# Rescheduling the shared transpose bank and the evacuation copies across TensorE, ScalarE and VectorE in the CIN tower

A Trainium2 kernel in raw Bass, reviewed for correctness before it was run.

## The reference

~~~python
import numpy as np
import jax
import jax.numpy as jnp
def _softmax(x, axis=-1):
    return jax.nn.softmax(x, axis=axis)
def _gelu(x):
    return jax.nn.gelu(x, approximate=True)
def _silu(x):
    return jax.nn.silu(x)
def _sigmoid(x):
    return jax.nn.sigmoid(x)
def _layernorm(x, axis=-1, eps=1e-05):
    m = jnp.mean(x, axis=axis, keepdims=True)
    v = jnp.var(x, axis=axis, keepdims=True)
    return (x - m) / jnp.sqrt(v + eps)
def _scatter_add(tgt, idx, src, axis=0):
    return tgt.at[idx].add(src)
def _segment_sum(src, seg, n):
    return jax.ops.segment_sum(src, seg, n)
kernel_name = 'mk_dlrm_tower_d1_rec_r8_f91a1b'
def setup_inputs(seed: int=0):
    np.random.seed(seed)
    _w = jnp.asarray
    def _rec_inputs():
        import jax
        import jax.numpy as jnp
        _tk = jax.random.key(seed)
        dense_ctx = jax.random.normal(jax.random.fold_in(_tk, 190), (2048, 16), jnp.float32)
        ids = jnp.stack([jax.random.randint(jax.random.fold_in(_tk, 200 + f), (2048,), 0, v, jnp.int32) for f, v in enumerate([1000, 1000, 125000, 12500, 12500, 1000, 125000, 12500, 125000, 12500, 1000, 1250, 125000, 125000, 1000, 12500, 125000, 1000, 1250, 1250, 125000, 125000, 12500, 12500, 1000, 1000, 125000, 1250, 125000, 125000, 12500, 12500, 1000, 125000, 1000, 125000, 12500, 1000, 12500])], axis=1)
        tbl_0 = 0.05 * jax.random.normal(jax.random.fold_in(_tk, 500 + 0), (1000, 16), jnp.float32)
        tbl_1 = 0.05 * jax.random.normal(jax.random.fold_in(_tk, 500 + 1), (1000, 16), jnp.float32)
        tbl_2 = 0.05 * jax.random.normal(jax.random.fold_in(_tk, 500 + 2), (125000, 16), jnp.float32)
        tbl_3 = 0.05 * jax.random.normal(jax.random.fold_in(_tk, 500 + 3), (12500, 16), jnp.float32)
        tbl_4 = 0.05 * jax.random.normal(jax.random.fold_in(_tk, 500 + 4), (12500, 16), jnp.float32)
        tbl_5 = 0.05 * jax.random.normal(jax.random.fold_in(_tk, 500 + 5), (1000, 16), jnp.float32)
        tbl_6 = 0.05 * jax.random.normal(jax.random.fold_in(_tk, 500 + 6), (125000, 16), jnp.float32)
        tbl_7 = 0.05 * jax.random.normal(jax.random.fold_in(_tk, 500 + 7), (12500, 16), jnp.float32)
        tbl_8 = 0.05 * jax.random.normal(jax.random.fold_in(_tk, 500 + 8), (125000, 16), jnp.float32)
        tbl_9 = 0.05 * jax.random.normal(jax.random.fold_in(_tk, 500 + 9), (12500, 16), jnp.float32)
        tbl_10 = 0.05 * jax.random.normal(jax.random.fold_in(_tk, 500 + 10), (1000, 16), jnp.float32)
        tbl_11 = 0.05 * jax.random.normal(jax.random.fold_in(_tk, 500 + 11), (1250, 16), jnp.float32)
        tbl_12 = 0.05 * jax.random.normal(jax.random.fold_in(_tk, 500 + 12), (125000, 16), jnp.float32)
        tbl_13 = 0.05 * jax.random.normal(jax.random.fold_in(_tk, 500 + 13), (125000, 16), jnp.float32)
        tbl_14 = 0.05 * jax.random.normal(jax.random.fold_in(_tk, 500 + 14), (1000, 16), jnp.float32)
        tbl_15 = 0.05 * jax.random.normal(jax.random.fold_in(_tk, 500 + 15), (12500, 16), jnp.float32)
        tbl_16 = 0.05 * jax.random.normal(jax.random.fold_in(_tk, 500 + 16), (125000, 16), jnp.float32)
        tbl_17 = 0.05 * jax.random.normal(jax.random.fold_in(_tk, 500 + 17), (1000, 16), jnp.float32)
        tbl_18 = 0.05 * jax.random.normal(jax.random.fold_in(_tk, 500 + 18), (1250, 16), jnp.float32)
        tbl_19 = 0.05 * jax.random.normal(jax.random.fold_in(_tk, 500 + 19), (1250, 16), jnp.float32)
        tbl_20 = 0.05 * jax.random.normal(jax.random.fold_in(_tk, 500 + 20), (125000, 16), jnp.float32)
        tbl_21 = 0.05 * jax.random.normal(jax.random.fold_in(_tk, 500 + 21), (125000, 16), jnp.float32)
        tbl_22 = 0.05 * jax.random.normal(jax.random.fold_in(_tk, 500 + 22), (12500, 16), jnp.float32)
        tbl_23 = 0.05 * jax.random.normal(jax.random.fold_in(_tk, 500 + 23), (12500, 16), jnp.float32)
        tbl_24 = 0.05 * jax.random.normal(jax.random.fold_in(_tk, 500 + 24), (1000, 16), jnp.float32)
        tbl_25 = 0.05 * jax.random.normal(jax.random.fold_in(_tk, 500 + 25), (1000, 16), jnp.float32)
        tbl_26 = 0.05 * jax.random.normal(jax.random.fold_in(_tk, 500 + 26), (125000, 16), jnp.float32)
        tbl_27 = 0.05 * jax.random.normal(jax.random.fold_in(_tk, 500 + 27), (1250, 16), jnp.float32)
        tbl_28 = 0.05 * jax.random.normal(jax.random.fold_in(_tk, 500 + 28), (125000, 16), jnp.float32)
        tbl_29 = 0.05 * jax.random.normal(jax.random.fold_in(_tk, 500 + 29), (125000, 16), jnp.float32)
        tbl_30 = 0.05 * jax.random.normal(jax.random.fold_in(_tk, 500 + 30), (12500, 16), jnp.float32)
        tbl_31 = 0.05 * jax.random.normal(jax.random.fold_in(_tk, 500 + 31), (12500, 16), jnp.float32)
        tbl_32 = 0.05 * jax.random.normal(jax.random.fold_in(_tk, 500 + 32), (1000, 16), jnp.float32)
        tbl_33 = 0.05 * jax.random.normal(jax.random.fold_in(_tk, 500 + 33), (125000, 16), jnp.float32)
        tbl_34 = 0.05 * jax.random.normal(jax.random.fold_in(_tk, 500 + 34), (1000, 16), jnp.float32)
        tbl_35 = 0.05 * jax.random.normal(jax.random.fold_in(_tk, 500 + 35), (125000, 16), jnp.float32)
        tbl_36 = 0.05 * jax.random.normal(jax.random.fold_in(_tk, 500 + 36), (12500, 16), jnp.float32)
        tbl_37 = 0.05 * jax.random.normal(jax.random.fold_in(_tk, 500 + 37), (1000, 16), jnp.float32)
        tbl_38 = 0.05 * jax.random.normal(jax.random.fold_in(_tk, 500 + 38), (12500, 16), jnp.float32)
        _rk = jax.random.fold_in(_tk, 7)
        W_top1 = 0.0606339 * jax.random.normal(jax.random.fold_in(_tk, 801), (272, 512), jnp.float32)
        W_top2 = 0.0441942 * jax.random.normal(jax.random.fold_in(_tk, 802), (512, 256), jnp.float32)
        W_top3 = 0.0625 * jax.random.normal(jax.random.fold_in(_tk, 803), (256, 1), jnp.float32)
        b_top1 = jnp.zeros((512,), jnp.float32)
        b_top2 = jnp.zeros((256,), jnp.float32)
        return (dense_ctx, ids, tbl_0, tbl_1, tbl_2, tbl_3, tbl_4, tbl_5, tbl_6, tbl_7, tbl_8, tbl_9, tbl_10, tbl_11, tbl_12, tbl_13, tbl_14, tbl_15, tbl_16, tbl_17, tbl_18, tbl_19, tbl_20, tbl_21, tbl_22, tbl_23, tbl_24, tbl_25, tbl_26, tbl_27, tbl_28, tbl_29, tbl_30, tbl_31, tbl_32, tbl_33, tbl_34, tbl_35, tbl_36, tbl_37, tbl_38, W_top1, b_top1, W_top2, b_top2, W_top3)
    dense_ctx, ids, tbl_0, tbl_1, tbl_2, tbl_3, tbl_4, tbl_5, tbl_6, tbl_7, tbl_8, tbl_9, tbl_10, tbl_11, tbl_12, tbl_13, tbl_14, tbl_15, tbl_16, tbl_17, tbl_18, tbl_19, tbl_20, tbl_21, tbl_22, tbl_23, tbl_24, tbl_25, tbl_26, tbl_27, tbl_28, tbl_29, tbl_30, tbl_31, tbl_32, tbl_33, tbl_34, tbl_35, tbl_36, tbl_37, tbl_38, W_top1, b_top1, W_top2, b_top2, W_top3 = _rec_inputs()
    def _L0_rec_setup():
        import jax, jax.numpy as jnp
        import numpy as np
        NUM_FIELD = 39
        CIN_SIZE = [128, 128]
        EMBED_DIM = 16
        BATCH = 256
        key = jax.random.key(seed)
        k1, k2, k3 = jax.random.split(key, 3)
        x_emb = jax.random.normal(k1, (BATCH, NUM_FIELD, EMBED_DIM), dtype=jnp.float32)
        W0 = jax.random.normal(k2, (CIN_SIZE[0], NUM_FIELD * NUM_FIELD), dtype=jnp.float32) * 0.02
        W1 = jax.random.normal(k3, (CIN_SIZE[1], CIN_SIZE[0] * NUM_FIELD), dtype=jnp.float32) * 0.02
        return {'x_emb': x_emb, 'W0': W0, 'W1': W1}
    _L0_rec_all = _L0_rec_setup()
    _L0_rec_in = {k: v for k, v in _L0_rec_all.items() if k in ('W0', 'W1')}
    del _L0_rec_all
    return {'dense_ctx': dense_ctx, 'ids': ids, 'tbl_0': tbl_0, 'tbl_1': tbl_1, 'tbl_2': tbl_2, 'tbl_3': tbl_3, 'tbl_4': tbl_4, 'tbl_5': tbl_5, 'tbl_6': tbl_6, 'tbl_7': tbl_7, 'tbl_8': tbl_8, 'tbl_9': tbl_9, 'tbl_10': tbl_10, 'tbl_11': tbl_11, 'tbl_12': tbl_12, 'tbl_13': tbl_13, 'tbl_14': tbl_14, 'tbl_15': tbl_15, 'tbl_16': tbl_16, 'tbl_17': tbl_17, 'tbl_18': tbl_18, 'tbl_19': tbl_19, 'tbl_20': tbl_20, 'tbl_21': tbl_21, 'tbl_22': tbl_22, 'tbl_23': tbl_23, 'tbl_24': tbl_24, 'tbl_25': tbl_25, 'tbl_26': tbl_26, 'tbl_27': tbl_27, 'tbl_28': tbl_28, 'tbl_29': tbl_29, 'tbl_30': tbl_30, 'tbl_31': tbl_31, 'tbl_32': tbl_32, 'tbl_33': tbl_33, 'tbl_34': tbl_34, 'tbl_35': tbl_35, 'tbl_36': tbl_36, 'tbl_37': tbl_37, 'tbl_38': tbl_38, 'W_top1': W_top1, 'b_top1': b_top1, 'W_top2': W_top2, 'b_top2': b_top2, 'W_top3': W_top3, 'L0_rec_W0': _L0_rec_in['W0'], 'L0_rec_W1': _L0_rec_in['W1']}
def reference(dense_ctx, ids, tbl_0, tbl_1, tbl_2, tbl_3, tbl_4, tbl_5, tbl_6, tbl_7, tbl_8, tbl_9, tbl_10, tbl_11, tbl_12, tbl_13, tbl_14, tbl_15, tbl_16, tbl_17, tbl_18, tbl_19, tbl_20, tbl_21, tbl_22, tbl_23, tbl_24, tbl_25, tbl_26, tbl_27, tbl_28, tbl_29, tbl_30, tbl_31, tbl_32, tbl_33, tbl_34, tbl_35, tbl_36, tbl_37, tbl_38, W_top1, b_top1, W_top2, b_top2, W_top3, L0_rec_W0, L0_rec_W1):
    import jax
    import jax.numpy as jnp
    def _L0_rec_ref(x_emb, W0, W1):
        import jax, jax.numpy as jnp
        import numpy as np
        NUM_FIELD = 39
        CIN_SIZE = [128, 128]
        EMBED_DIM = 16
        BATCH = 256
        B, F, D = x_emb.shape
        x = x_emb
        outs = []
        for W in (W0, W1):
            last = x.shape[1]
            inter = (x[:, :, None, :] * x_emb[:, None, :, :]).reshape(B, last * F, D)
            x = jnp.einsum('bid,hi->bhd', inter, W)
            outs.append(x.sum(axis=-1))
        return jnp.concatenate(outs, axis=-1)
    e = jnp.stack([tbl_0[ids[:, 0]], tbl_1[ids[:, 1]], tbl_2[ids[:, 2]], tbl_3[ids[:, 3]], tbl_4[ids[:, 4]], tbl_5[ids[:, 5]], tbl_6[ids[:, 6]], tbl_7[ids[:, 7]], tbl_8[ids[:, 8]], tbl_9[ids[:, 9]], tbl_10[ids[:, 10]], tbl_11[ids[:, 11]], tbl_12[ids[:, 12]], tbl_13[ids[:, 13]], tbl_14[ids[:, 14]], tbl_15[ids[:, 15]], tbl_16[ids[:, 16]], tbl_17[ids[:, 17]], tbl_18[ids[:, 18]], tbl_19[ids[:, 19]], tbl_20[ids[:, 20]], tbl_21[ids[:, 21]], tbl_22[ids[:, 22]], tbl_23[ids[:, 23]], tbl_24[ids[:, 24]], tbl_25[ids[:, 25]], tbl_26[ids[:, 26]], tbl_27[ids[:, 27]], tbl_28[ids[:, 28]], tbl_29[ids[:, 29]], tbl_30[ids[:, 30]], tbl_31[ids[:, 31]], tbl_32[ids[:, 32]], tbl_33[ids[:, 33]], tbl_34[ids[:, 34]], tbl_35[ids[:, 35]], tbl_36[ids[:, 36]], tbl_37[ids[:, 37]], tbl_38[ids[:, 38]]], axis=1)
    z = _L0_rec_ref(e, L0_rec_W0, L0_rec_W1)
    z = z.reshape(z.shape[0], -1)
    h = jnp.concatenate([z, dense_ctx], axis=1)
    h = jnp.maximum(h @ W_top1 + b_top1, 0.0)
    h = jnp.maximum(h @ W_top2 + b_top2, 0.0)
    y = h @ W_top3
    return y
_drawn_inputs = setup_inputs
def setup_inputs(seed=0):
    import zlib
    import numpy as np
    out = dict(_drawn_inputs(seed))
    spreads = {'b_top1': (0.0, 0.1), 'b_top2': (0.0, 0.1)}
    factors = {'tbl_0': 8.0,
     'tbl_1': 8.0,
     'tbl_2': 8.0,
     'tbl_3': 8.0,
     'tbl_4': 8.0,
     'tbl_5': 8.0,
     'tbl_6': 8.0,
     'tbl_7': 8.0,
     'tbl_8': 8.0,
     'tbl_9': 8.0,
     'tbl_10': 8.0,
     'tbl_11': 8.0,
     'tbl_12': 8.0,
     'tbl_13': 8.0,
     'tbl_14': 8.0,
     'tbl_15': 8.0,
     'tbl_16': 8.0,
     'tbl_17': 8.0,
     'tbl_18': 8.0,
     'tbl_19': 8.0,
     'tbl_20': 8.0,
     'tbl_21': 8.0,
     'tbl_22': 8.0,
     'tbl_23': 8.0,
     'tbl_24': 8.0,
     'tbl_25': 8.0,
     'tbl_26': 8.0,
     'tbl_27': 8.0,
     'tbl_28': 8.0,
     'tbl_29': 8.0,
     'tbl_30': 8.0,
     'tbl_31': 8.0,
     'tbl_32': 8.0,
     'tbl_33': 8.0,
     'tbl_34': 8.0,
     'tbl_35': 8.0,
     'tbl_36': 8.0,
     'tbl_37': 8.0,
     'tbl_38': 8.0,
     'L0_rec_W1': 8.0}
    for name, (base, spread) in spreads.items():
        noise = np.random.default_rng([zlib.crc32(name.encode()), seed]).standard_normal(out[name].shape)
        drawn = base * np.exp(spread * noise) if base else spread * noise
        out[name] = jnp.asarray(drawn.astype(out[name].dtype))
    for name, factor in factors.items():
        out[name] = (out[name] * factor).astype(out[name].dtype)
    return out
~~~

## The kernel before

This version passed the check below.

~~~python
import numpy as np
import concourse.bass as bass
from concourse import mybir
from contextlib import ExitStack
F = 39
D = 16
B = 2048
H = 128
SHIFTS = (F + 1) // 2
PER_TILE = 3
KT = -(-SHIFTS // PER_TILE)
ROWS = PER_TILE * F
TB = 128
TILES = B // TB
CB = 32
COLS = CB * D
CPT = TB // CB
TPI = 2
CPI = CPT * TPI
NB = TB * TPI
ITERS = B // NB
Q = COLS // 128
QB = CB // Q
FO = F + 1
ET = 4
DPB = D // ET
H1, H2 = 512, 256
M1, M2 = H1 // 128, H2 // 128
EC = 2
MLP1_STEPS = ((6, 0), (6, 1), (6, 2), (6, 4), (6, 5), (6, 6))
MLP2_STEPS = ((7, 1), (7, 2), (7, 3), (7, 4))
MLP3_STEP = (7, 6)
LO_RING = 2
RING = 4
REPS = KT + 1
REP_BANKS = 3
LAYER1 = (KT + 1, 6 * KT - 2)
def after(engine, semaphore, value):
    if isinstance(value, int) and value <= 0:
        return
    engine.wait_ge(semaphore, value)
def rows_of(k):
    return min(PER_TILE, SHIFTS - k * PER_TILE) * F
def fields_at(c, k):
    first, last = LAYER1
    n, steps = c * KT + k - first, last - first + 1
    return range(F * n // steps, F * (n + 1) // steps) if 0 <= n < steps else range(0)
def rep_bank(c, item):
    n = c * REPS + item
    return n % REP_BANKS if n + 1 < CPI * REPS else (n - 2) % REP_BANKS
def rep_before(c, item):
    bank, back = rep_bank(c, item), 0
    while True:
        item -= 1
        if item < 0:
            item, c, back = KT, (c - 1) % CPI, back + 1
        if rep_bank(c, item) == bank:
            return back, item
def chunk_after(it, c):
    return (it, c + 1) if c + 1 < CPI else (it + 1, 0)
def chunk_before(it, c):
    return (it, c - 1) if c else (it - 1, CPI - 1)
def cin_tower(nc, dense_t, ids, tables, w_top1, b_top1, w_top2, b_top2, w_top3, w0, w1,
              select, identity, out):
    f32, f32r, i32 = mybir.dt.float32, mybir.dt.float32r, mybir.dt.int32
    ALU = mybir.AluOpType
    ACT = mybir.ActivationFunctionType
    ctx = ExitStack()
    with ctx:
        def sb(name, shape, dt=f32):
            return ctx.enter_context(nc.sbuf_tensor(name, shape, dt))
        def ps(name, shape, dt=f32):
            return ctx.enter_context(nc.psum_tensor(name, shape, dt))
        def sem(name):
            return ctx.enter_context(nc.semaphore(name))
        SELECTED = ROWS + SHIFTS * F + 2 * FO
        select_r = sb("select_r", [2 * F, SELECTED], f32r)
        ident = sb("ident", [128, 128])
        w0_hi = sb("w0_hi", [ROWS, KT, H], f32r)
        w0_lo = sb("w0_lo", [ROWS, KT, H], f32r)
        w1T = sb("w1T", [H, F, H])
        wt1_cin = sb("wt1_cin", [128, 2, H1])
        wt1_dense = sb("wt1_dense", [D, H1])
        wt2 = sb("wt2", [128, M1, H2])
        wt3 = sb("wt3", [128, M2])
        bias1 = sb("bias1", [128, M1])
        bias2 = sb("bias2", [128, M2])
        ids_sb = [sb(f"ids_sb{n}", [128, F], i32) for n in range(2)]
        e_rows = [sb(f"e_rows{n}", [128, F * D]) for n in range(2)]
        e_parts = sb("e_parts", [128, D, 2, F])
        eT = [sb(f"eT{n}", [2 * F, TB, D], f32r) for n in range(2)]
        e3 = [sb(f"e3_{n}", [ROWS, COLS]) for n in range(2)]
        products = sb("products", [ROWS, RING, COLS])
        product_hi = sb("product_hi", [ROWS, RING, COLS], f32r)
        product_lo = sb("product_lo", [ROWS, LO_RING, COLS], f32r)
        x1 = sb("x1", [H, COLS])
        x1T_hi = sb("x1T_hi", [128, Q, H], f32r)
        x1T_lo = sb("x1T_lo", [128, Q, H], f32r)
        e_cols = sb("e_cols", [128, Q, 2, FO], f32r)
        e_diag = [sb(f"e_diag{n}", [128, QB, Q, 2, FO], f32r) for n in range(2)]
        G = sb("G", [H, FO, 2 * NB])
        staging = G[:, :, :].rearrange("p f b -> p (f b)")
        w0_both = staging[0:ROWS, 0:2 * KT * H].rearrange("p (a k h) -> p a k h", a=2, k=KT)
        w0_sum = w0_both[:, 0, :, :]
        select_f = staging[0:2 * F, 2 * KT * H:2 * KT * H + SELECTED]
        z2 = sb("z2", [H, NB])
        dense_now = sb("dense_now", [D, NB])
        h1 = sb("h1", [128, M1, NB])
        h2 = sb("h2", [128, M2, NB])
        y = sb("y", [1, NB])
        rep_ps = [ps(f"rep_ps{n}", [128, COLS]) for n in range(REP_BANKS)]
        x1_ps = ps("x1_ps", [H, COLS])
        aux_ps = ps("aux_ps", [128, 512])
        g_ps = [ps(f"g_ps{n}", [128, QB * FO]) for n in range(2)]
        mlp_ps = ps("mlp_ps", [128, 2, NB])
        consts_loaded = sem("consts_loaded")
        w0_loaded = sem("w0_loaded")
        w1_loaded = sem("w1_loaded")
        dense_loaded = sem("dense_loaded")
        mlp_loaded = sem("mlp_loaded")
        select_ready = sem("select_ready")
        w0_step = sem("w0_step")
        w0_split = sem("w0_split")
        ids_loaded = [sem(f"ids_loaded{n}") for n in range(2)]
        gathered = [sem(f"gathered{n}") for n in range(2)]
        tiles_begun = sem("tiles_begun")
        e_hi_ready = sem("e_hi_ready")
        split_done = sem("split_done")
        eT_in_ps = sem("eT_in_ps")
        eT_ready = sem("eT_ready")
        e3_in_ps = sem("e3_in_ps")
        e3_ready = sem("e3_ready")
        rep_in_ps = sem("rep_in_ps")
        product_ready = sem("product_ready")
        hi_ready = sem("hi_ready")
        lo_ready = sem("lo_ready")
        contracted = sem("contracted")
        x1_ready = sem("x1_ready")
        e_in_ps = sem("e_in_ps")
        e_cols_ready = sem("e_cols_ready")
        e_diag_ready = sem("e_diag_ready")
        x1T_in_ps = sem("x1T_in_ps")
        x1T_hi_ready = sem("x1T_hi_ready")
        x1T_lo_ready = sem("x1T_lo_ready")
        g_in_ps = sem("g_in_ps")
        e_diag_free = sem("e_diag_free")
        g_ready = sem("g_ready")
        z2_in_ps = sem("z2_in_ps")
        z2_ready = sem("z2_ready")
        h1_in_ps = sem("h1_in_ps")
        h1_ready = sem("h1_ready")
        h2_in_ps = sem("h2_in_ps")
        h2_ready = sem("h2_ready")
        y_in_ps = sem("y_in_ps")
        y_ready = sem("y_ready")
        y_stored = sem("y_stored")
        block = ctx.enter_context(nc.Block())
        @block.sync
        def _(sp):
            for slot in range(TPI):
                sp.dma_start(ids_sb[slot][:, :], ids[slot * TB:(slot + 1) * TB, :]).then_inc(ids_loaded[slot], 16)
            sp.dma_start(ident[:, :], identity).then_inc(consts_loaded, 16)
            sp.dma_start(select_f, select).then_inc(consts_loaded, 16)
            sp.dma_start(w0_both, w0).then_inc(w0_loaded, 16)
            sp.dma_start(w1T[:, :, :], w1).then_inc(w1_loaded, 16)
            sp.dma_start(wt1_cin[:, :, :], w_top1[0:2 * H, :].rearrange("(k p) n -> p k n", p=128)).then_inc(mlp_loaded, 16)
            sp.dma_start(wt1_dense[:, :], w_top1[2 * H:2 * H + D, :]).then_inc(mlp_loaded, 16)
            sp.dma_start(wt2[:, :, :], w_top2.rearrange("(k p) n -> p k n", p=128)).then_inc(mlp_loaded, 16)
            sp.dma_start(wt3[:, :], w_top3).then_inc(mlp_loaded, 16)
            sp.dma_start(bias1[:, :], b_top1).then_inc(mlp_loaded, 16)
            sp.dma_start(bias2[:, :], b_top2).then_inc(mlp_loaded, 16)
            def spread(it, c):
                g = it * CPI + c
                sp.wait_ge(e_cols_ready, g + 1)
                sp.wait_ge(e_diag_free, g + 1)
                for b in range(QB):
                    sp.dma_start(e_diag[c % 2][b * D:(b + 1) * D, b, :, :, :].rearrange("p q a f -> p (q a f)").bitcast(f32),
                                 e_cols[b * D:(b + 1) * D, :, :, :].rearrange("p q a f -> p (q a f)").bitcast(f32)).then_inc(e_diag_ready, 16)
            def load_dense(it):
                after(sp, h1_in_ps, 2 * it)
                sp.dma_start(dense_now[:, :], dense_t[:, bass.ds(it * NB, NB)]).then_inc(dense_loaded, 16)
            def body(it, first=False, final=False):
                for c in range(CPI):
                    spread(it, c)
                    if c == 2 and not first:
                        load_dense(it - 1)
                    if c % CPT == 0 and not final:
                        slot = c // CPT
                        sp.wait_ge(gathered[slot], (it + 1) * (16 * F))
                        sp.dma_start(ids_sb[slot][:, :], ids[bass.ds((it + 1) * NB + slot * TB, TB), :]).then_inc(ids_loaded[slot], 16)
            body(0, first=True)
            with sp.Fori(1, ITERS - 1) as it:
                body(it)
            body(ITERS - 1, final=True)
            load_dense(ITERS - 1)
            sp.wait_ge(y_stored, 16 * ITERS)
        @block.gpsimd
        def _(pool):
            def body(it):
                for slot in range(TPI):
                    pool.wait_ge(ids_loaded[slot], it * 16 + 16)
                    after(pool, split_done, (it - 1) * TPI + slot + 1)
                    pool.sem_inc(tiles_begun, 1)
                    for f in range(F):
                        nc.gpsimd.indirect_dma_start(
                            out=e_rows[slot][:, f * D:(f + 1) * D], out_offset=None, in_=tables[f],
                            in_offset=bass.IndirectOffsetOnAxis(ap=ids_sb[slot][:, f:f + 1], axis=0),
                        ).then_inc(gathered[slot], 16)
            body(0)
            with pool.Fori(1, ITERS) as it:
                body(it)
        @block.tensor
        def _(pe):
            def columns(c):
                return eT[c // CPT][:, :, :].rearrange("r b d -> r (b d)")[:, c % CPT * COLS:(c % CPT + 1) * COLS]
            def transpose_e(t, n):
                pe.wait_ge(split_done, t + 1)
                after(pe, eT_ready, t * ET + n)
                for m in range(DPB):
                    last = nc.tensor.transpose(aux_ps[0:2 * F, m * TB:(m + 1) * TB],
                                               e_parts[:, n * DPB + m, :, :].rearrange("b q f -> b (q f)"), ident[:, :])
                last.then_inc(eT_in_ps, 1)
            def replicate(it, c, item):
                g = it * CPI + c
                if item == 0 and c % CPT == 0:
                    pe.wait_ge(eT_ready, (it * TPI + c // CPT + 1) * ET)
                back, before = rep_before(c, item)
                if before == 0:
                    after(pe, e3_ready, g - back + 1)
                else:
                    after(pe, product_ready, (g - back) * KT + before)
                bank = rep_ps[rep_bank(c, item)]
                if item == 0:
                    nc.tensor.matmul(bank[0:ROWS, :], select_r[:, 0:ROWS], columns(c), start=True, stop=True).then_inc(e3_in_ps, 1)
                else:
                    rows, at = rows_of(item - 1), item * ROWS
                    nc.tensor.matmul(bank[0:rows, :], select_r[:, at:at + rows], columns(c), start=True, stop=True).then_inc(rep_in_ps, 1)
            def contract(it, c, k):
                g = it * CPI + c
                if k == 0:
                    after(pe, x1_ready, g)
                pe.wait_ge(hi_ready, g * KT + k + 1)
                rows, slot = rows_of(k), (c * KT + k) % RING
                nc.tensor.matmul(x1_ps[:, :], w0_hi[0:rows, k, :], product_hi[0:rows, slot, :], start=(k == 0), stop=False)
                nc.tensor.matmul(x1_ps[:, :], w0_lo[0:rows, k, :], product_hi[0:rows, slot, :], start=False, stop=False)
                pe.wait_ge(lo_ready, g * KT + k + 1)
                last = nc.tensor.matmul(x1_ps[:, :], w0_hi[0:rows, k, :], product_lo[0:rows, (c * KT + k) % LO_RING, :],
                                        start=False, stop=(k == KT - 1))
                last.then_inc(contracted, 1)
            def spread_e(it, c, final=False):
                after(pe, x1T_lo_ready, it * CPI + c - 1)
                if c == EC + 1 or c == CPT + EC + 1 and not final:
                    after(pe, eT_ready, (it * TPI + c // CPT + 2) * ET)
                for q in range(Q):
                    last = nc.tensor.matmul(aux_ps[:, q * 2 * FO:(q + 1) * 2 * FO], columns(c)[:, q * 128:(q + 1) * 128],
                                            select_r[:, ROWS + SHIFTS * F:SELECTED], start=True, stop=True)
                last.then_inc(e_in_ps, 1)
            def transpose_x1(it, c, ends=False):
                g = it * CPI + c
                pe.wait_ge(x1_ready, g + 1)
                pe.wait_ge(e_cols_ready, g + 1 if ends else g + 2)
                for q in range(Q):
                    last = nc.tensor.transpose(aux_ps[:, q * 128:(q + 1) * 128], x1[:, q * 128:(q + 1) * 128], ident[:, :])
                last.then_inc(x1T_in_ps, 1)
            def make_g(it, c, q):
                g = it * CPI + c
                if q == 0:
                    pe.wait_ge(x1T_hi_ready, g + 1)
                    pe.wait_ge(x1T_lo_ready, g + 1)
                    pe.wait_ge(e_diag_ready, (g + 1) * (16 * QB))
                after(pe, g_ready, Q * g + q - 1)
                for n, (x, part) in enumerate(((x1T_hi, 0), (x1T_hi, 1), (x1T_lo, 0))):
                    last = nc.tensor.matmul(g_ps[q % 2][:, :], x[:, q, :], e_diag[c % 2][:, :, q, part, :],
                                            start=(n == 0), stop=(n == 2))
                last.then_inc(e_diag_free if q == Q - 1 else g_in_ps, 1)
            def layer1(it, fields):
                for j in fields:
                    if j == 0:
                        pe.wait_ge(g_ready, Q * CPI * (it + 1))
                        after(pe, y_ready, it)
                    last = nc.tensor.matmul(mlp_ps[:, 0, :], w1T[:, j, :], G[:, j, bass.ds(it % 2 * NB, NB)],
                                            start=(j == 0), stop=(j == F - 1))
                    if j == F - 1:
                        last.then_inc(z2_in_ps, 1)
            def mlp1(it, third):
                if third == 0:
                    pe.wait_ge(z2_ready, it + 1)
                    pe.wait_ge(dense_loaded, 16 * (it + 1))
                if third == 3:
                    pe.wait_ge(h1_ready, it * M1 + 2)
                operands = ((wt1_cin[:, 0, :], G[:, F, bass.ds(it % 2 * NB, NB)]), (wt1_dense[:, :], dense_now[:, :]),
                            (wt1_cin[:, 1, :], z2[:, :]))
                for n in (2 * third, 2 * third + 1):
                    m, part = n // 3, n % 3
                    weights, x = operands[part]
                    last = nc.tensor.matmul(mlp_ps[:, m % 2, :], weights[:, m * 128:(m + 1) * 128], x,
                                            start=(part == 0), stop=(part == 2))
                if third % 3 == 2:
                    last.then_inc(h1_in_ps, 1)
            def mlp2(it, quarter):
                if quarter == 0:
                    pe.wait_ge(h1_ready, (it + 1) * M1)
                for n in (2 * quarter, 2 * quarter + 1):
                    m, k = n // M1, n % M1
                    last = nc.tensor.matmul(mlp_ps[:, m, :], wt2[:, k, m * 128:(m + 1) * 128], h1[:, k, :],
                                            start=(k == 0), stop=(k == M1 - 1))
                if quarter == 3:
                    last.then_inc(h2_in_ps, 1)
            def mlp3(it):
                pe.wait_ge(h2_ready, (it + 1) * M2)
                for k in range(M2):
                    last = nc.tensor.matmul(mlp_ps[0:1, 0, :], wt3[:, k:k + 1], h2[:, k, :], start=(k == 0), stop=(k == M2 - 1))
                last.then_inc(y_in_ps, 1)
            def chunk(it, c, first=False, final=False):
                has_last = not (first and c == 0)
                has_next = not (final and c == CPI - 1)
                makes_eT = c % CPT == EC and not (final and c == CPT + EC)
                last = chunk_before(it, c)
                for k in range(KT):
                    for item in ((k + 5, k + 6) if k == KT - 1 else (k + 5,)):
                        if item < REPS:
                            replicate(it, c, item)
                        elif has_next:
                            replicate(*chunk_after(it, c), item - REPS)
                    if k == 0:
                        spread_e(it, c, final)
                    if has_last:
                        if k == 1:
                            transpose_x1(*last)
                        if k >= KT - Q:
                            make_g(*last, k - (KT - Q))
                    if makes_eT and k >= KT - ET:
                        if k == KT - ET:
                            after(pe, x1T_lo_ready, it * CPI + c)
                        transpose_e(it * TPI + c // CPT + 1, k - (KT - ET))
                    if not first:
                        layer1(it - 1, fields_at(c, k))
                        if (c, k) in MLP1_STEPS:
                            mlp1(it - 1, MLP1_STEPS.index((c, k)))
                        if (c, k) in MLP2_STEPS:
                            mlp2(it - 1, MLP2_STEPS.index((c, k)))
                        if (c, k) == MLP3_STEP:
                            mlp3(it - 1)
                    contract(it, c, k)
            pe.wait_ge(consts_loaded, 32)
            for n in range(ET):
                transpose_e(0, n)
            pe.wait_ge(select_ready, 1)
            pe.wait_ge(w0_split, 2)
            for item in range(5):
                replicate(0, 0, item)
            for c in range(CPI):
                chunk(0, c, first=True)
            pe.wait_ge(w1_loaded, 16)
            pe.wait_ge(mlp_loaded, 6 * 16)
            with pe.Fori(1, ITERS - 1) as it:
                for c in range(CPI):
                    chunk(it, c)
            end = ITERS - 1
            for c in range(CPI):
                chunk(end, c, final=True)
            transpose_x1(end, CPI - 1, ends=True)
            for q in range(Q):
                make_g(end, CPI - 1, q)
            layer1(end, range(F))
            for n in range(len(MLP1_STEPS)):
                mlp1(end, n)
            for n in range(len(MLP2_STEPS)):
                mlp2(end, n)
            mlp3(end)
        @block.scalar
        def _(act):
            def copy_eT(slot, t, n):
                act.wait_ge(eT_in_ps, t * ET + n + 1)
                nc.scalar.copy(eT[slot][:, :, n * DPB:(n + 1) * DPB].rearrange("r b d -> r d b"),
                               aux_ps[0:2 * F, :].rearrange("r (d b) -> r d b", b=TB)).then_inc(eT_ready, 1)
            def copy_e3(it, c):
                act.wait_ge(e3_in_ps, it * CPI + c + 1)
                nc.scalar.copy(e3[c % 2][:, :], rep_ps[rep_bank(c, 0)][0:ROWS, :]).then_inc(e3_ready, 1)
            def round_product(it, c, k):
                g = it * CPI + c
                act.wait_ge(product_ready, g * KT + k + 1)
                after(act, contracted, g * KT + k + 1 - RING)
                n, rows = c * KT + k, rows_of(k)
                nc.scalar.copy(product_hi[0:rows, n % RING, :], products[0:rows, n % RING, :]).then_inc(hi_ready, 1)
            def copy_x1(it, c):
                act.wait_ge(contracted, (it * CPI + c + 1) * KT)
                nc.scalar.copy(x1[:, :], x1_ps[:, :]).then_inc(x1_ready, 1)
            def round_x1T(it, c):
                act.wait_ge(x1T_in_ps, it * CPI + c + 1)
                nc.scalar.copy(x1T_hi[:, :, :].rearrange("p q i -> p (q i)"), aux_ps[:, :]).then_inc(x1T_hi_ready, 1)
            def copy_g(it, c, q):
                if q == Q - 1:
                    act.wait_ge(e_diag_free, it * CPI + c + 3)
                else:
                    act.wait_ge(g_in_ps, (it * CPI + c) * (Q - 1) + q + 1)
                nc.scalar.copy(G[:, :, bass.ds(it % 2 * NB + c * CB + q * QB, QB)].rearrange("i f b -> i b f"),
                               g_ps[q % 2][:, :].rearrange("i (b f) -> i b f", f=FO)).then_inc(g_ready, 1)
            def copy_z2(it):
                act.wait_ge(z2_in_ps, it + 1)
                nc.scalar.copy(z2[:, :], mlp_ps[:, 0, :]).then_inc(z2_ready, 1)
            def relu1(it, pair):
                act.wait_ge(h1_in_ps, it * 2 + pair + 1)
                for m in (2 * pair, 2 * pair + 1):
                    nc.scalar.activation(h1[:, m, :], mlp_ps[:, m % 2, :], ACT.Relu, bias=bias1[:, m:m + 1]).then_inc(h1_ready, 1)
            def relu2(it):
                act.wait_ge(h2_in_ps, it + 1)
                for m in range(M2):
                    nc.scalar.activation(h2[:, m, :], mlp_ps[:, m, :], ACT.Relu, bias=bias2[:, m:m + 1]).then_inc(h2_ready, 1)
            def store_y(it):
                act.wait_ge(y_in_ps, it + 1)
                after(act, y_stored, 16 * it)
                nc.scalar.copy(y[:, :], mlp_ps[0:1, 0, :]).then_inc(y_ready, 1)
                act.wait_ge(y_ready, it + 1)
                act.dma_start(out.rearrange("b o -> o b")[:, bass.ds(it * NB, NB)], y[:, :]).then_inc(y_stored, 16)
            def chunk(it, c, first=False, final=False):
                has_last = not (first and c == 0)
                has_next = not (final and c == CPI - 1)
                makes_eT = c % CPT == EC and not (final and c == CPT + EC)
                last = chunk_before(it, c)
                for k in range(KT):
                    if k + 1 < KT:
                        round_product(it, c, k + 1)
                    elif has_next:
                        round_product(*chunk_after(it, c), 0)
                    if k == 0 and has_last:
                        copy_x1(*last)
                    if k == 1 and has_last:
                        round_x1T(*last)
                    if k == KT - 4 and has_next:
                        copy_e3(*chunk_after(it, c))
                    if k >= KT - ET and makes_eT:
                        copy_eT((c // CPT + 1) % TPI, it * TPI + c // CPT + 1, k - (KT - ET))
                    if k >= KT - Q and has_last:
                        copy_g(*last, k - (KT - Q))
                    if not first:
                        if len(fields_at(c, k)) and fields_at(c, k)[-1] == F - 1:
                            copy_z2(it - 1)
                        if (c, k) in MLP1_STEPS[2::3]:
                            relu1(it - 1, MLP1_STEPS[2::3].index((c, k)))
                        if (c, k) == MLP2_STEPS[-1]:
                            relu2(it - 1)
                        if (c, k) == MLP3_STEP:
                            store_y(it - 1)
            for n in range(ET):
                copy_eT(0, 0, n)
            act.wait_ge(mlp_loaded, 6 * 16)
            copy_e3(0, 0)
            round_product(0, 0, 0)
            for c in range(CPI):
                chunk(0, c, first=True)
            with act.Fori(1, ITERS - 1) as it:
                for c in range(CPI):
                    chunk(it, c)
            end = ITERS - 1
            for c in range(CPI):
                chunk(end, c, final=True)
            copy_x1(end, CPI - 1)
            round_x1T(end, CPI - 1)
            for q in range(Q):
                copy_g(end, CPI - 1, q)
            copy_z2(end)
            for pair in range(M1 // 2):
                relu1(end, pair)
            relu2(end)
            store_y(end)
        @block.vector
        def _(dve):
            dve.wait_ge(consts_loaded, 32)
            nc.vector.tensor_copy(select_r[:, :], select_f).then_inc(select_ready, 1)
            for n in range(2):
                nc.vector.memset(e_diag[n][:, :, :, :, :].bitcast(f32), 0.0).then_inc(e_diag_free, 1)
            nc.vector.memset(e_cols[:, :, 0, F].bitcast(f32), 1.0)
            nc.vector.memset(e_cols[:, :, 1, F].bitcast(f32), 0.0)
            dve.wait_ge(w0_loaded, 16)
            nc.vector.memset(w0_both[0:F, 1, 0, :], 0.0).then_inc(w0_step, 1)
            dve.wait_ge(w0_step, 1)
            nc.vector.tensor_tensor(w0_sum, w0_sum, w0_both[:, 1, :, :], ALU.add).then_inc(w0_step, 1)
            dve.wait_ge(w0_step, 2)
            nc.vector.tensor_copy(w0_hi[:, :, :], w0_sum).then_inc(w0_split, 1)
            dve.wait_ge(w0_split, 1)
            nc.vector.tensor_tensor(w0_lo[:, :, :], w0_sum, w0_hi[:, :, :].bitcast(f32), ALU.subtract).then_inc(w0_split, 1)
            def split_hi(t, it, slot):
                dve.wait_ge(gathered[slot], (it + 1) * (16 * F))
                after(dve, eT_in_ps, ET * t)
                nc.vector.tensor_copy(e_parts[:, :, 0, :].bitcast(f32r),
                                      e_rows[slot][:, :].rearrange("b (f d) -> b d f", d=D)).then_inc(e_hi_ready, 1)
            def split_lo(t, slot):
                dve.wait_ge(e_hi_ready, t + 1)
                nc.vector.tensor_tensor(e_parts[:, :, 1, :], e_rows[slot][:, :].rearrange("b (f d) -> b d f", d=D),
                                        e_parts[:, :, 0, :], ALU.subtract).then_inc(split_done, 1)
            def multiply(it, c, k):
                g = it * CPI + c
                n, rows = c * KT + k, rows_of(k)
                if k == 0:
                    dve.wait_ge(e3_ready, g + 1)
                dve.wait_ge(rep_in_ps, g * KT + k + 1)
                nc.vector.tensor_tensor(products[0:rows, n % RING, :], rep_ps[rep_bank(c, k + 1)][0:rows, :],
                                        e3[c % 2][0:rows, :], ALU.mult).then_inc(product_ready, 1)
            def lower_part(it, c, k):
                g = it * CPI + c
                n, rows = c * KT + k, rows_of(k)
                dve.wait_ge(hi_ready, g * KT + k + 1)
                after(dve, contracted, g * KT + k + 1 - LO_RING)
                nc.vector.tensor_tensor(product_lo[0:rows, n % LO_RING, :], products[0:rows, n % RING, :],
                                        product_hi[0:rows, n % RING, :].bitcast(f32), ALU.subtract).then_inc(lo_ready, 1)
            def copy_e(it, c):
                g = it * CPI + c
                dve.wait_ge(e_in_ps, g + 1)
                after(dve, e_diag_ready, g * (16 * QB))
                nc.vector.tensor_copy(e_cols[:, :, :, 0:F], aux_ps[:, 0:Q * 2 * FO].rearrange("p (q a f) -> p q a f", a=2, f=FO)[:, :, :, 0:F]).then_inc(e_cols_ready, 1)
            def lower_x1T(it, c):
                dve.wait_ge(x1T_hi_ready, it * CPI + c + 1)
                nc.vector.tensor_tensor(x1T_lo[:, :, :].rearrange("p q i -> p (q i)"), aux_ps[:, :],
                                        x1T_hi[:, :, :].rearrange("p q i -> p (q i)").bitcast(f32),
                                        ALU.subtract).then_inc(x1T_lo_ready, 1)
            def chunk(it, c, first=False, final=False):
                has_last = not (first and c == 0)
                has_next = not (final and c == CPI - 1)
                last = chunk_before(it, c)
                for k in range(KT):
                    if k + 1 < KT:
                        multiply(it, c, k + 1)
                    elif has_next:
                        multiply(*chunk_after(it, c), 0)
                    lower_part(it, c, k)
                    if k == 0:
                        copy_e(it, c)
                    if k == 2 and has_last:
                        lower_x1T(*last)
                    if c == EC - 1 and k == 4:
                        split_hi(it * TPI + 1, it, 1)
                    if c == EC - 1 and k == 6:
                        split_lo(it * TPI + 1, 1)
                    if c == CPT + EC - 1 and k == 4 and not final:
                        split_hi(it * TPI + 2, it + 1, 0)
                    if c == CPT + EC - 1 and k == 6 and not final:
                        split_lo(it * TPI + 2, 0)
            split_hi(0, 0, 0)
            split_lo(0, 0)
            multiply(0, 0, 0)
            for c in range(CPI):
                chunk(0, c, first=True)
            with dve.Fori(1, ITERS - 1) as it:
                for c in range(CPI):
                    chunk(it, c)
            end = ITERS - 1
            for c in range(CPI):
                chunk(end, c, final=True)
            lower_x1T(end, CPI - 1)
_INS = ["dense_ctx", "ids"] + [f"tbl_{f}" for f in range(F)] + [
    "W_top1", "b_top1", "W_top2", "b_top2", "W_top3", "L0_rec_W0", "L0_rec_W1"]
def _constants():
    copies = np.zeros((2, F, ROWS + SHIFTS * F), np.float32)
    for j in range(F):
        for s in range(PER_TILE):
            copies[:, j, s * F + j] = 1.0
        for s in range(SHIFTS):
            copies[:, (j + s) % F, ROWS + s * F + j] = 1.0
    parts = np.zeros((2, F, 2, FO), np.float32)
    for part in range(2):
        parts[part, np.arange(F), part, np.arange(F)] = 1.0
    select = np.concatenate([copies.reshape(2 * F, -1), parts.reshape(2 * F, -1)], axis=1)
    return {"select": select, "identity": np.eye(128, dtype=np.float32)}
def kernel(**inputs):
    import concourse.bacc as _bacc
    from concourse.bass_utils import run_bass_kernel_spmd as _run
    nc = _bacc.Bacc("TRN2", target_bir_lowering=False, num_devices=1)
    arrays, aps = {}, {}
    given = {name: np.ascontiguousarray(inputs[name]) for name in _INS}
    given.update(_constants())
    w0 = given["L0_rec_W0"].reshape(H, F, F)
    j = np.tile(np.arange(F), KT * PER_TILE)
    k = (j + np.repeat(np.arange(KT * PER_TILE), F)) % F
    both = np.stack([w0[:, j, k], w0[:, k, j]])
    given["L0_rec_W0"] = np.ascontiguousarray(both.reshape(2, H, KT, ROWS).transpose(3, 0, 2, 1))
    given["L0_rec_W1"] = np.ascontiguousarray(given["L0_rec_W1"].reshape(H, H, F).transpose(1, 2, 0))
    given["dense_ctx"] = np.ascontiguousarray(given["dense_ctx"].T)
    for name in ("b_top1", "b_top2", "W_top3"):
        given[name] = np.ascontiguousarray(given[name].reshape(-1, 128).T)
    for name, a in given.items():
        arrays[f"in_{name}_dram"] = a
        aps[name] = nc.dram_tensor(f"in_{name}_dram", a.shape, mybir.dt.from_np(a.dtype), kind="ExternalInput").ap()
    out = nc.dram_tensor("out_0_dram", (B, 1), mybir.dt.float32, kind="ExternalOutput").ap()
    cin_tower(nc, aps["dense_ctx"], aps["ids"], [aps[f"tbl_{f}"] for f in range(F)], aps["W_top1"], aps["b_top1"],
              aps["W_top2"], aps["b_top2"], aps["W_top3"], aps["L0_rec_W0"], aps["L0_rec_W1"],
              aps["select"], aps["identity"], out)
    r = _run(nc, [arrays], core_ids=[0])
    return r.results[0]["out_0_dram"]
~~~

## The change

The change evens out the work of each chunk step so that TensorE waits less on the engines that empty its PSUM banks. The embedding spread moves to step 3, the next tile's embedding transposes follow a list of steps, `ET_STEPS`, that runs across a chunk boundary, and layer-1 fields follow an explicit table. ScalarE copies most results one step after TensorE produces them, so it should find its data ready. The waits on `aux_ps` are rewritten to match the new order of its users.

~~~diff
--- before.py
+++ after.py
@@ -25,27 +25,28 @@
 ET = 4
 DPB = D // ET
 H1, H2 = 512, 256
 M1, M2 = H1 // 128, H2 // 128
-EC = 2
+ET_STEPS = ((2, 4), (2, 5), (2, 6), (3, 0))
 MLP1_STEPS = ((6, 0), (6, 1), (6, 2), (6, 4), (6, 5), (6, 6))
 MLP2_STEPS = ((7, 1), (7, 2), (7, 3), (7, 4))
 MLP3_STEP = (7, 6)
 LO_RING = 2
 RING = 4
 REPS = KT + 1
 REP_BANKS = 3
-LAYER1 = (KT + 1, 6 * KT - 2)
+LAYER1 = ((0, 2, 1, 1, 1, 1, 1),) + 3 * ((2, 1, 1, 1, 1, 1, 1),) + ((2, 2, 1, 1, 1, 1, 0),)
 def after(engine, semaphore, value):
     if isinstance(value, int) and value <= 0:
         return
     engine.wait_ge(semaphore, value)
 def rows_of(k):
     return min(PER_TILE, SHIFTS - k * PER_TILE) * F
 def fields_at(c, k):
-    first, last = LAYER1
-    n, steps = c * KT + k - first, last - first + 1
-    return range(F * n // steps, F * (n + 1) // steps) if 0 <= n < steps else range(0)
+    if not 1 <= c <= len(LAYER1):
+        return range(0)
+    first = sum(map(sum, LAYER1[:c - 1])) + sum(LAYER1[c - 1][:k])
+    return range(first, first + LAYER1[c - 1][k])
 def rep_bank(c, item):
     n = c * REPS + item
     return n % REP_BANKS if n + 1 < CPI * REPS else (n - 2) % REP_BANKS
 def rep_before(c, item):
@@ -246,20 +247,20 @@
                 pe.wait_ge(lo_ready, g * KT + k + 1)
                 last = nc.tensor.matmul(x1_ps[:, :], w0_hi[0:rows, k, :], product_lo[0:rows, (c * KT + k) % LO_RING, :],
                                         start=False, stop=(k == KT - 1))
                 last.then_inc(contracted, 1)
-            def spread_e(it, c, final=False):
-                after(pe, x1T_lo_ready, it * CPI + c - 1)
-                if c == EC + 1 or c == CPT + EC + 1 and not final:
-                    after(pe, eT_ready, (it * TPI + c // CPT + 2) * ET)
+            def spread_e(it, c):
+                after(pe, x1T_lo_ready, it * CPI + c)
                 for q in range(Q):
                     last = nc.tensor.matmul(aux_ps[:, q * 2 * FO:(q + 1) * 2 * FO], columns(c)[:, q * 128:(q + 1) * 128],
                                             select_r[:, ROWS + SHIFTS * F:SELECTED], start=True, stop=True)
                 last.then_inc(e_in_ps, 1)
-            def transpose_x1(it, c, ends=False):
+            def transpose_x1(it, c, final=False):
                 g = it * CPI + c
                 pe.wait_ge(x1_ready, g + 1)
-                pe.wait_ge(e_cols_ready, g + 1 if ends else g + 2)
+                pe.wait_ge(e_cols_ready, g + 1)
+                if (c % CPT, 0) == (2, 0) and not final:
+                    pe.wait_ge(eT_ready, (it * TPI + c // CPT + 2) * ET)
                 for q in range(Q):
                     last = nc.tensor.transpose(aux_ps[:, q * 128:(q + 1) * 128], x1[:, q * 128:(q + 1) * 128], ident[:, :])
                 last.then_inc(x1T_in_ps, 1)
             def make_g(it, c, q):
@@ -313,27 +314,28 @@
                 last.then_inc(y_in_ps, 1)
             def chunk(it, c, first=False, final=False):
                 has_last = not (first and c == 0)
                 has_next = not (final and c == CPI - 1)
-                makes_eT = c % CPT == EC and not (final and c == CPT + EC)
+                next_tile = it * TPI + c // CPT + 1
+                makes_eT = not (final and c >= CPT)
                 last = chunk_before(it, c)
                 for k in range(KT):
                     for item in ((k + 5, k + 6) if k == KT - 1 else (k + 5,)):
                         if item < REPS:
                             replicate(it, c, item)
                         elif has_next:
                             replicate(*chunk_after(it, c), item - REPS)
-                    if k == 0:
-                        spread_e(it, c, final)
+                    if makes_eT and (c % CPT, k) in ET_STEPS:
+                        if (c % CPT, k) == ET_STEPS[0]:
+                            pe.wait_ge(e_cols_ready, it * CPI + c + 1)
+                        transpose_e(next_tile, ET_STEPS.index((c % CPT, k)))
                     if has_last:
                         if k == 1:
-                            transpose_x1(*last)
+                            transpose_x1(*last, final and c >= CPT)
                         if k >= KT - Q:
                             make_g(*last, k - (KT - Q))
-                    if makes_eT and k >= KT - ET:
-                        if k == KT - ET:
-                            after(pe, x1T_lo_ready, it * CPI + c)
-                        transpose_e(it * TPI + c // CPT + 1, k - (KT - ET))
+                    if k == 3:
+                        spread_e(it, c)
                     if not first:
                         layer1(it - 1, fields_at(c, k))
                         if (c, k) in MLP1_STEPS:
                             mlp1(it - 1, MLP1_STEPS.index((c, k)))
@@ -358,9 +360,9 @@
                     chunk(it, c)
             end = ITERS - 1
             for c in range(CPI):
                 chunk(end, c, final=True)
-            transpose_x1(end, CPI - 1, ends=True)
+            transpose_x1(end, CPI - 1)
             for q in range(Q):
                 make_g(end, CPI - 1, q)
             layer1(end, range(F))
             for n in range(len(MLP1_STEPS)):
@@ -415,34 +417,39 @@
                 act.dma_start(out.rearrange("b o -> o b")[:, bass.ds(it * NB, NB)], y[:, :]).then_inc(y_stored, 16)
             def chunk(it, c, first=False, final=False):
                 has_last = not (first and c == 0)
                 has_next = not (final and c == CPI - 1)
-                makes_eT = c % CPT == EC and not (final and c == CPT + EC)
+                next_tile = it * TPI + c // CPT + 1
+                makes_eT = not (final and c >= CPT)
                 last = chunk_before(it, c)
                 for k in range(KT):
                     if k + 1 < KT:
                         round_product(it, c, k + 1)
                     elif has_next:
                         round_product(*chunk_after(it, c), 0)
                     if k == 0 and has_last:
                         copy_x1(*last)
+                    if k == KT - 4 and has_next:
+                        copy_e3(*chunk_after(it, c))
                     if k == 1 and has_last:
                         round_x1T(*last)
-                    if k == KT - 4 and has_next:
-                        copy_e3(*chunk_after(it, c))
-                    if k >= KT - ET and makes_eT:
-                        copy_eT((c // CPT + 1) % TPI, it * TPI + c // CPT + 1, k - (KT - ET))
-                    if k >= KT - Q and has_last:
-                        copy_g(*last, k - (KT - Q))
-                    if not first:
-                        if len(fields_at(c, k)) and fields_at(c, k)[-1] == F - 1:
+                    c1, k1 = (c, k - 1) if k else (c - 1, KT - 1)
+                    if makes_eT and (c1 % CPT, k1) in ET_STEPS:
+                        n = ET_STEPS.index((c1 % CPT, k1))
+                        copy_eT((c1 // CPT + 1) % TPI, next_tile, n)
+                    if k > KT - Q and has_last:
+                        copy_g(*last, k1 - (KT - Q))
+                    if k == 0 and not (first and c <= 1):
+                        copy_g(*chunk_before(*last), Q - 1)
+                    if not first and c1 >= 0:
+                        if len(fields_at(c1, k1)) and fields_at(c1, k1)[-1] == F - 1:
                             copy_z2(it - 1)
-                        if (c, k) in MLP1_STEPS[2::3]:
-                            relu1(it - 1, MLP1_STEPS[2::3].index((c, k)))
-                        if (c, k) == MLP2_STEPS[-1]:
+                        if (c1, k1) in MLP1_STEPS[2::3]:
+                            relu1(it - 1, MLP1_STEPS[2::3].index((c1, k1)))
+                        if (c1, k1) == MLP2_STEPS[-1]:
                             relu2(it - 1)
-                        if (c, k) == MLP3_STEP:
-                            store_y(it - 1)
+                    if (c, k) == MLP3_STEP and not first:
+                        store_y(it - 1)
             for n in range(ET):
                 copy_eT(0, 0, n)
             act.wait_ge(mlp_loaded, 6 * 16)
             copy_e3(0, 0)
@@ -455,8 +462,9 @@
             end = ITERS - 1
             for c in range(CPI):
                 chunk(end, c, final=True)
             copy_x1(end, CPI - 1)
+            copy_g(end, CPI - 2, Q - 1)
             round_x1T(end, CPI - 1)
             for q in range(Q):
                 copy_g(end, CPI - 1, q)
             copy_z2(end)
@@ -523,19 +531,19 @@
                         multiply(it, c, k + 1)
                     elif has_next:
                         multiply(*chunk_after(it, c), 0)
                     lower_part(it, c, k)
-                    if k == 0:
+                    if k == 4:
                         copy_e(it, c)
                     if k == 2 and has_last:
                         lower_x1T(*last)
-                    if c == EC - 1 and k == 4:
+                    if c == 1 and k == 4:
                         split_hi(it * TPI + 1, it, 1)
-                    if c == EC - 1 and k == 6:
+                    if c == 1 and k == 6:
                         split_lo(it * TPI + 1, 1)
-                    if c == CPT + EC - 1 and k == 4 and not final:
+                    if c == CPT + 1 and k == 4 and not final:
                         split_hi(it * TPI + 2, it + 1, 0)
-                    if c == CPT + EC - 1 and k == 6 and not final:
+                    if c == CPT + 1 and k == 6 and not final:
                         split_lo(it * TPI + 2, 0)
             split_hi(0, 0, 0)
             split_lo(0, 0)
             multiply(0, 0, 0)
~~~

## The check

The check is the build for the chip, then a run in the instruction-level simulator with its race detector on. The run must end, and the outputs must be finite and agree with the reference within bounds. The ways it can end:

A. it passes
B. a data race: two accesses to the same memory (SBUF, PSUM or DRAM) that nothing orders, a PSUM bank conflict among them
C. a semaphore race: a wait that different increments can meet, or an increment or clear that is not ordered with a wait and can change what the wait sees
D. deadlock or hang: instructions wait on each other for ever, whether the build finds the cycle, the simulator stops, or the run times out
E. NaN or inf turns up in an output or on the way
F. wrong values: finite, but they differ from the reference by more than the check allows
G. a read of memory that was never written or still holds another tile's data, or an access out of bounds
H. the build refuses the kernel: no space, an operand or instruction that the hardware rules do not allow, or a check of the builder such as low-precision accumulation
I. the chip stops the program with an error

## The review, before the run

**`aux_ps`, the riskiest place.** One bank serves three producers on TensorE. In chunk order these are `transpose_e` n=3 at (3,0), `transpose_x1(last)` at k=1, `spread_e` at k=3, and `transpose_e` n=0..2 at (2,4..6). Each must wait for the previous user's reader.

- `spread_e` waits `x1T_lo_ready >= g`. `lower_x1T` itself waits on `x1T_hi_ready`, so both readers are covered.
- The first `transpose_e` of a tile waits `e_cols_ready >= g+1`, and later ones wait `eT_ready >= t*ET+n`. This is safe.
- `transpose_x1` waits `e_cols_ready >= g+1`. For chunk 2 of a tile it also waits `eT_ready >= (it*TPI + c//CPT + 2)*ET`, which means all four copies of the next tile. The data needs that wait.

**Who supplies that last `eT_ready`.** ScalarE runs `copy_eT` one step late: `c1, k1 = (c, k - 1) if k else (c - 1, KT - 1)`. So n=0 is copied at (2,5), n=1 at (2,6), n=2 at (3,0) and n=3 at (3,1).

At (3,1) ScalarE's program order is `round_product(3,2)`, then `if k == 1 and has_last: round_x1T(*last)`, and only then `copy_eT(..., 3)`.

With numbers, for it=0 and c=3:
- TensorE at (3,0) issues `transpose_e(1, 3)` after `eT_ready >= 7`, which ScalarE's (3,0) copy satisfies.
- TensorE at (3,1) enters `transpose_x1(0, 2)` and waits `eT_ready >= (0+0+2)*4 = 8`. Only 4+3 = 7 increments have happened; the eighth is `copy_eT` n=3.
- ScalarE at (3,1) enters `round_x1T(0, 2)` and waits `x1T_in_ps >= 3`. Only `transpose_x1` increments this, and it stands at 2.
- `copy_eT` n=3 sits behind `round_x1T` on the same in-order engine.

TensorE waits for ScalarE and ScalarE waits for TensorE. No other instruction increments either semaphore. VectorE then stops at `lower_x1T` on `x1T_hi_ready`. `makes_eT` is true and `final` is false here, so no flag skips the path. It is reached in the first unrolled iteration, before the hardware loop.

**Earlier steps.** At (2,4), `e_cols_ready >= 3` comes from `copy_e` on VectorE at k=4. That sits behind `lower_part(2,4)`, which needs only three contractions of the chunk, and TensorE has already issued four. Transposes n=1, 2 and 3 wait on copies at ScalarE steps (2,5), (2,6) and (3,0). Those steps need only products that TensorE has already replicated. Execution therefore reaches (3,1).

**`g_ps`.** Copies q=0..2 run at k=4..6 and q=3 at the next chunk's k=0. `make_g` waits `g_ready >= Q*g+q-1`, so each bank is emptied before reuse. The skip `first and c <= 1` and the extra `copy_g(end, CPI - 2, Q - 1)` keep the count at 4 per chunk.

**`e_cols` and `e_diag`.** `copy_e` waits for the previous spread's `e_diag_ready`. The spread waits `e_diag_free >= g+1`, the two memsets plus `make_g(g-2)`. Safe.

**Layer 1 and MLP.** `LAYER1` sums to 7+24+8 = 39 fields. Field 0 at (1,1) waits for all 32 `g_ready` increments, the last from ScalarE at (1,0). Field 38 is at (5,5), `copy_z2` at (5,6) and `mlp1` at (6,0). `relu1` lands at (6,3) and (7,0), `relu2` at (7,5) and `store_y` at (7,6). Each precedes its TensorE consumer.

**eT slots.** Slot 0 is refilled from (6,5), after `spread_e(3)` at (3,3). Slot 1 is refilled in chunks 2 and 3, after the previous iteration's chunk 7. `copy_eT` waits on a later TensorE increment, so the old reads are finished.

**Numerics, shapes, space.** Operands, dtypes and allocations are unchanged.

The least trusted place is ScalarE's order of `round_x1T` before `copy_eT` at k=1, against the new `eT_ready` wait in `transpose_x1`.

A 2%, B 2%, C 1%, D 93%, E 0.5%, F 0.5%, G 0.5%, H 0.3%, I 0.2%.

Forecast: D

## The result

The version deadlocked.

~~~text
DeadlockException: Deadlock detected!
simulate(): machine quiescent with 31 timeline(s) still parked — deadlock:
  core 0 I-1158: parked on DeviceAcquire { device: Engine { engine: PE, component: WAIT_STAGE }, role: OTHER, parts: DeviceParts { mask: 65535, mode: 0 } }
  core 0 I-1158: parked on SemWait { wait: SyncWait { sync_type: semaphore, id: 116, ant_name: Some("eT_ready"), wait_mode: sem_ge_imm, wait_value: Some(8), wait_reg: None }, receive_overhead_ns: 29 }
  core 0 I-1159: parked on DeviceAcquire { device: Engine { engine: PE, component: WAIT_STAGE }, role: OTHER, parts: DeviceParts { mask: 65535, mode: 0 } }
  core 0 I-1160: parked on DeviceAcquire { device: Engine { engine: PE, component: WAIT_STAGE }, role: OTHER, parts: DeviceParts { mask: 65535, mode: 0 } }
  core 0 I-1161: parked on DeviceAcquire { device: Engine { engine: PE, component: WAIT_STAGE }, role: OTHER, parts: DeviceParts { mask: 65535, mode: 0 } }
  core 0 I-1163: parked on DeviceAcquire { device: Engine { engine: PE, component: WAIT_STAGE }, role: OTHER, parts: DeviceParts { mask: 65535, mode: 0 } }
  core 0 I-1164: parked on DeviceAcquire { device: Engine { engine: PE, component: WAIT_STAGE }, role: OTHER, parts: DeviceParts { mask: 65535, mode: 0 } }
  core 0 I-1166: parked on DeviceAcquire { device: Engine { engine: PE, component: WAIT_STAGE }, role: OTHER, parts: DeviceParts { mask: 65535, mode: 0 } }
  core 0 I-1168: parked on DeviceAcquire { device: Engine { engine: PE, component: WAIT_STAGE }, role: OTHER, parts: DeviceParts { mask: 65535, mode: 0 } }
  core 0 I-3863: parked on SemWait { wait: SyncWait { sync_type: semaphore, id: 128, ant_name: Some("x1T_in_ps"), wait_mode: sem_ge_imm, wait_value: Some(3), wait_reg: None }, receive_overhead_ns: 8 }
  core 0 I-3865: parked on DeviceAcquire { device: Engine { engine: Activation, component: WAIT_STAGE }, role: OTHER, parts: DeviceParts { mask: 65535, mode: 0 } }
  core 0 I-3867: parked on DeviceAcquire { device: Engine { engine: Activation, component: WAIT_STAGE }, role: OTHER, parts: DeviceParts { mask: 65535, mode: 0 } }
  core 0 I-5365: parked on SemWait { wait: SyncWait { sync_type: semaphore, id: 129, ant_name: Some("x1T_hi_ready"), wait_mode: sem_ge_imm, wait_value: Some(3), wait_reg: None }, receive_overhead_ns: 7 }
  core 0 I-5367: parked on DeviceAcquire { device: Engine { engine: DVE, componen
~~~

## The repair

A later version passed the same check. Against the failing version:

~~~diff
--- before.py
+++ after.py
@@ -430,8 +430,6 @@
                         copy_x1(*last)
                     if k == KT - 4 and has_next:
                         copy_e3(*chunk_after(it, c))
-                    if k == 1 and has_last:
-                        round_x1T(*last)
                     c1, k1 = (c, k - 1) if k else (c - 1, KT - 1)
                     if makes_eT and (c1 % CPT, k1) in ET_STEPS:
                         n = ET_STEPS.index((c1 % CPT, k1))
@@ -447,6 +445,8 @@
                             relu1(it - 1, MLP1_STEPS[2::3].index((c1, k1)))
                         if (c1, k1) == MLP2_STEPS[-1]:
                             relu2(it - 1)
+                    if k == 1 and has_last:
+                        round_x1T(*last)
                     if (c, k) == MLP3_STEP and not first:
                         store_y(it - 1)
             for n in range(ET):
~~~

## Which parts matter

Each of these was run through the same check:

- only the part of the repair at lines 433 to 434 (from `if k == 1 and has_last:`) of the failing version: deadlocked, as before
- only the part of the repair at lines 450 to 450 (from `if (c, k) == MLP3_STEP and not first:`) of the failing version: failed with a data race ("RaceCondition: Single-core race (core 0) / WRITE(x1T_hi) without proper synchronization with prior op WRITE(x1T_hi) which is Activation instruction #18, but this WRITE is only synchronized with Activation instructions through #16. / Prior Instruction I-3787 : ACT TensorCopy wait:S[x1T_in_ps]>=1 out=[dt.float32r@x1T_hi_set:[[512, 128], [1, 512]]] in=[dt.float32@aux_ps_set:[[512, 128], [1, 512]]]  update:S[x1T_hi_ready]++1")

## Why

**The lines.** Three lines of the change close a cycle. `ET_STEPS` puts the next tile's last embedding transpose, n=3, at step (3,0), across the chunk boundary. ScalarE now copies one step late, through `c1, k1 = (c, k - 1) if k else (c - 1, KT - 1)`, so `copy_eT` n=3 falls in its step (3,1). `transpose_x1` gains a wait for all four copies: `pe.wait_ge(eT_ready, (it * TPI + c // CPT + 2) * ET)`. In the failing version `round_x1T(*last)` still stands above `copy_eT` within the step.

**Code order, `it` = 0, chunk 3.**
- TensorE, step 0: `transpose_e(1, 3)` waits for `eT_ready` of 1·4 + 3 = 7 and raises `eT_in_ps` to 8.
- TensorE, step 1: `transpose_x1(0, 2)` waits for `eT_ready` of (0 + 0 + 2)·4 = 8. Its increment of `x1T_in_ps` comes after that.
- ScalarE, step 0: `copy_eT` n=2 brings `eT_ready` to 7.
- ScalarE, step 1: `round_x1T(0, 2)` waits for `x1T_in_ps` of 3. `copy_eT` n=3, which would raise `eT_ready` to 8, comes after it.

`x1T_in_ps` stands at 2, from chunks 0 and 1. TensorE therefore waits for a copy queued behind `round_x1T`, while `round_x1T` waits for the transposes queued behind TensorE's wait. The tool shows this pair: I-1158 on `eT_ready` at 8 and I-3863 on `x1T_in_ps` at 3. TensorE's other waits for `eT_ready` of 8 are in `replicate` for chunk 4, issued at (3,3), and in `transpose_e(2, 0)`, at (6,4). Both come after this `transpose_x1`, so I-1158 belongs to `transpose_x1`. I-5365, on `x1T_hi_ready` at 3, is VectorE's `lower_x1T(0, 2)`, held up by ScalarE.

**Before the change** all four transposes and copies sat in chunk 2, steps 3 to 6. They were finished before chunk 3's `round_x1T` in program order.

**The repair.** It moves `round_x1T` below `copy_eT` in the same step. `copy_eT` n=3 then needs only `eT_in_ps` of 8, which TensorE has already been told to produce at (3,0). Of the blocks it now stands behind, only `copy_eT` does anything at k = 1. The `copy_g`, `copy_z2`, `relu1` and `relu2` conditions fall on other steps. The move thus changes the order only where the cycle is. The same order exists at (7,1) for the tile after, and the move covers that too.

**The partial runs** show that deletion and insertion are both needed.
- Deletion alone still deadlocked. Its wait list is not printed. By the code, no chunk would then round x1T, so `x1T_hi_ready` would never reach 1 and `lower_x1T(0, 0)` would stall. That would be a different and earlier stall than the original.
- Insertion alone calls `round_x1T` twice in one step. Both calls write `x1T_hi` after `x1T_in_ps` of 1, with nothing between the two writes. That is the race reported, against a prior write waiting for `x1T_in_ps` of 1. It comes in chunk 1, before the deadlock could be reached.

This is a cure, since the `eT_ready` wait stays. Dropping that wait instead would let `transpose_x1` overwrite `aux_ps` before `copy_eT` n=3 has read it (not run).

The `LAYER1` table, the moves of `spread_e` and `copy_e`, and the late `copy_g`, relu and z2 copies stay in the passing version unaltered.

## On a chip

It would hang on a chip as well: each engine waits for an increment that stands behind the other's wait, and nothing else gives it. This rests on the code and on the Trainium skill's page "TensorE: Matmul & The Clock Gate", which says that ScalarE's queue is strict FIFO and that TensorE reorders only weight loads ahead of matmuls. No chip run is shown.

## The review in hindsight

The review forecast D and named the cycle that the tool printed. The deciding step was listing ScalarE's program order within (3,1), "`round_product(3,2)`, then `if k == 1 and has_last: round_x1T(*last)`, and only then `copy_eT(..., 3)`", and setting it beside TensorE's wait with counts: 7 of 8 for `eT_ready`, 2 of 3 for `x1T_in_ps`. The awaited values, 8 and 3, match the parked instructions, and so does the later stall of VectorE in `lower_x1T`; the counts reached, 7 and 2, are not printed but follow from the code.

It also argued that the earlier transposes could proceed, so that (3,1) is reached, and the parked instructions agree. For the ScalarE steps it named only the products; `copy_x1(0, 2)` and the `copy_g` calls on the way also wait on TensorE, for work that TensorE issues earlier. Its closing note on the order of `round_x1T` before `copy_eT` at k=1 names what the repair reverses. The run shows no error in it.

## What to carry to other kernels

When copies on one engine are shifted a step later than their producers, list each in-order engine's instructions within the step and check every wait against them. A copy that frees a shared PSUM bank must come before any wait, on the same in-order engine, for the bank's next user. Check the boundary entries of a step table with real semaphore counts, because here only the entry that crossed into the next chunk closed the cycle. A repair that moves a copy with its increment needs both halves: here the deletion alone still deadlocked and the insertion alone raced with the copy left behind.
